# A change to a kernel

A Trainium2 kernel in raw Bass. Each change is traced through the code before it is run; then its result is given, and at the end why.

## The inputs

From the reference program:

~~~python
kernel_name = 'mk_conv_seq_d2_conv_nhwc64_r4_99efa2'
~~~

The reference program's inputs, by name, type and shape:

~~~text
x: float32 [4, 64, 64, 16]
L0_conv_g1: float32 [16]
L0_conv_b1: float32 [16]
L0_conv_g2: float32 [16]
L0_conv_b2: float32 [16]
L0_conv_w_te: float32 [16, 32]
L0_conv_b_te: float32 [32]
L0_conv_w_fc: float32 [64, 64]
L0_conv_b_fc: float32 [64]
L0_conv_w_tp: float32 [32, 16]
L0_conv_b_tp: float32 [16]
L0_conv_w_fe: float32 [16, 32]
L0_conv_b_fe: float32 [32]
L0_conv_w_dw: float32 [3, 3, 1, 32]
L0_conv_b_dw: float32 [32]
L0_conv_w_fp: float32 [32, 16]
L0_conv_b_fp: float32 [16]
L1_conv_w_hidden: float32 [16, 192]
L1_conv_w_qkv: float32 [3, 3, 192, 192]
L1_conv_w_out: float32 [64, 16]
L1_conv_ln1_scale: float32 [16]
L1_conv_ln1_bias: float32 [16]
L1_conv_ln2_scale: float32 [64]
L1_conv_ln2_bias: float32 [64]
~~~

## The kernel

This version passes the check below. Parts that the changes do not touch are left out, as marked.

~~~python
from contextlib import ExitStack
import numpy as np
import concourse.bass as bass
from concourse import mybir
F32, BF16 = mybir.dt.float32, mybir.dt.bfloat16
ACT = mybir.ActivationFunctionType
ALU = mybir.AluOpType
AX = mybir.AxisListType
P = 128
NB, S, C = 4, 64, 16
G2 = NB // 2
H0 = 32
U = S // 2 + 1
S2 = S + 2
HID = 192
CH = HID // 3
# ... lines 17 to 20 left out
FULL = P // C
# ... lines 22 to 27 left out
WJ = NX + 2
KW = WJ * C + WJ
WARM = 7
FPN = 96
# ... lines 32 to 44 left out
WTS, NWTS = columns(("teT", NB * C), ("te", H0), ("fc", 4 * H0), ("fc2", 4 * H0), ("vecs", len(VECS)), ("tp", 2 * C), ("fe", H0),
                    ("bfe", H0), ("dw", 3 * NX * H0), ("wfp", FPN), ("wo", 2 * C), ("b_tp", C), ("b_fp", C), ("hid", 2 * H0))
def constants():
# ... lines 48 to 84 left out
    put("ident", np.eye(P))
# ... lines 86 to 90 left out
    pr, pc = np.meshgrid(np.arange(8), np.arange(8), indexing="ij")
    ang = lambda f: 2 * np.pi * (f[0] * pr + f[1] * pc).ravel() / 8
    fr, fi, ir, ii = (np.zeros((32, 64)) for _ in range(4))
    for s, f in enumerate(slots):
        fr[s], fi[s] = np.cos(ang(f)), -np.sin(ang(f))
        ir[s], ii[s] = 2 * np.cos(ang(f)) / 64, -2 * np.sin(ang(f)) / 64
    for s, (f, h) in enumerate(((real[0], real[1]), (real[2], real[3])), start=len(slots)):
# ... lines 98 to 101 left out
    put("fq", np.tile(np.concatenate([fr, fi, fr, fi]).T, (2, 1)))
    put("fk", np.tile(np.concatenate([fr, fi, fi, fr]).T, (2, 1)))
    pair = (np.arange(32) >= len(slots))[:, None]
    put("inv4", np.concatenate([ir, np.where(pair, ii, -ir), np.where(pair, 0, ii), np.where(pair, 0, ii)]))
# ... lines 106 to 114 left out
def laid_out(i):
# ... lines 116 to 126 left out
    for n, v in enumerate(VECS):
# ... lines 128 to 132 left out
    for h in range(2):
        put("wo", i["L1_conv_w_out"], CH * h, C * h)
    put("fe", i["L0_conv_w_fe"])
    put("bfe", i["L0_conv_b_fe"][None])
    for dy in range(3):
        for xx in range(NX):
            for dx in range(3):
                j = xx + dx
                for row, n in ((j * C, C), (WJ * C + j, 1)):
                    put("dw", np.broadcast_to(i["L0_conv_w_dw"][dy, dx], (n, H0)), row, H0 * (NX * dy + xx))
    put("b_tp", np.broadcast_to(i["L0_conv_b_tp"], (P, C)))
    put("b_fp", np.broadcast_to(i["L0_conv_b_fp"], (P, C)))
    for q in range(2):
        put("hid", i["L1_conv_w_hidden"][:, 96 * q:96 * q + 96].T, at=H0 * q)
    wq = i["L1_conv_w_qkv"].transpose(2, 1, 0, 3).reshape(2, HID // 2, TAPS * HID).transpose(1, 0, 2)
    norm2 = np.concatenate([np.broadcast_to(i["L1_conv_" + v], (P, CH)) for v in ("ln2_scale", "ln2_bias")], 1)
    return w, np.ascontiguousarray(wq), np.ascontiguousarray(norm2)
def two_blocks(nc, x, weights, wqkv, first, more, taps, ones_rows, norm2, out):
    with ExitStack() as ctx:
        def sb(name, shape, dtype=F32):
            return ctx.enter_context(nc.sbuf_tensor(name, shape, dtype))
        def sem(name):
            return ctx.enter_context(nc.semaphore(name))
        psum = ctx.enter_context(nc.psum_tensor("psum", [P, 8 * 512], F32))
        bank = [psum[:, 512 * i:512 * i + 512] for i in range(8)]
        padded = nc.dram_tensor("padded", (SLOTS, C, NB, 8 * S2), F32, kind="Internal").ap()
        parts = nc.dram_tensor("parts", (NB, 8, 3, C, 8 * S2), BF16, kind="Internal").ap()
        kf, km, kt, wt = sb("kf", [P, NFIRST]), sb("km", [P, NMORE]), sb("kt", [C, NTAPC]), sb("wt", [P, NWTS])
        def const(name, rows=P):
            for place, k in ((FIRST, kf), (MORE, km), (TAPC, kt), (WTS, wt)):
                if name in place:
                    lo, hi = place[name]
                    return k[0:min(rows, k.shape[0]), lo:hi]
        def vec(name, rows=P):
            n = WTS["vecs"][0] + VECS.index(name)
            return wt[0:rows, n:n + 1]
        xt = sb("xt", [P, G2, S, C])
        x1 = sb("x1", [P, G2, S, C])
        x2 = sb("x2", [P, G2, S, C])
# ... lines 172 to 197 left out
        wq = sb("wq", [HID // 2, 2, TAPS, HID])
        wfold = x2[:, 0, :, :].rearrange("p x c -> p (x c)")[:, 0:2 * HID]
        w9 = sb("w9", [C, 2, HID])
        w9s = sb("w9s", [C, 3, HID], BF16)
        wc = sb("wc", [P, HID])
        wc9 = sb("wc9", [P, HID], BF16)
        tr9 = sb("tr9", [P, 2, 3, 10, S2], BF16)
        eps = sb("eps", [P, 2 + 10])
        tile = sb("tile", [P, 2, 4, P])
        tile9 = sb("tile9", [P, 2, 4, P // 2])
        tile9_bf = tile9[:, :, :, :].rearrange("p i t n -> p (i t n)").bitcast(BF16).rearrange("p (i t n) -> p i t n", i=2, t=4)
        ln2 = sb("ln2", [P, 2, CH])
# ... lines 210 to 217 stand in the diff
        qkv = [a.rearrange("p (e t n) -> p e t n", e=2, t=4) for a in
               (spec[:, 0:8 * HID], spec[:, 8 * HID:16 * HID], flat(sq)[:, 0:8 * HID], flat(x1)[:, 0:8 * HID])]
        fin = flat(sq)[:, 8 * HID:8 * HID + 512].rearrange("p (i n) -> p i n", i=2)
        ot = xt
        ld_x0, ld_x1, ld_first, ld_more, ld_taps, ld_w, ld_q, ld_ones = map(
            sem, "ld_x0 ld_x1 ld_first ld_more ld_taps ld_w ld_q ld_ones".split())
        ready0, zero9, tr_zero = sem("ready0"), sem("zero9"), sem("tr_zero")
        smix_done, te_mm, dw_w_mm, wc_mm, wfold_ready, w9_ready, w9_split, wc_ld = map(
            sem, "smix_done te_mm dw_w_mm wc_mm wfold_ready w9_ready w9_split wc_ld".split())
# ... lines 227 to 234 left out
        dw_mm, gelu2, fp_mm, x2_done = sem("dw_mm"), sem("gelu2"), sem("fp_mm"), sem("x2_done")
        tr_mm, tr_ev = sem("tr_mm"), sem("tr_ev")
# ... lines 237 to 239 left out
        im_ld = [[sem(f"im_ld{b2}{th}") for th in range(2)] for b2 in range(2)]
        tiled, qkv_mm, qkv_ev = sem("tiled"), sem("qkv_mm"), sem("qkv_ev")
        f_mm, k_ev, prod, o_mm = sem("f_mm"), sem("k_ev"), sem("prod"), sem("o_mm")
        o_centred, o_squared, o_var, o_sd, o_norm, gated = map(sem, "o_centred o_squared o_var o_sd o_norm gated".split())
        yt_mm, yt_ev, pj_mm, pj_ev, out_add, out_st = map(sem, "yt_mm yt_ev pj_mm pj_ev out_add out_st".split())
        ld_n2, gated_last, tiled9 = sem("ld_n2"), sem("gated_last"), sem("tiled9")
        block = ctx.enter_context(nc.Block())
        def spans(n):
            return slice(512 * n, min(512 * n + 512, UV))
# ... lines 249 to 252 left out
        def f1_evac(copy, j):
            g, c4 = divmod(j, 4)
            src = f1_bank(j)[:, 0:4 * 2 * U].rearrange("p (c b u) -> p c b u", c=4, b=2)
            return copy(f1[:, :, 2 * g:2 * g + 2, 4 * c4:4 * c4 + 4].rearrange("p u b c -> p c b u"), src)
        def mix_bank(n, turn):
            return bank[(4, 5, 6, 7, 0, 1)[(NB * n + turn) % 6]]
        def w_evac(copy, j):
            g, t4 = divmod(j, 4)
            src = bank[t4][0:WJ * C, :].rearrange("p (t b y) -> p t b y", t=4, b=2)
            return copy(uw[0:WJ * C, 4 * t4:4 * t4 + 4, 2 * g:2 * g + 2, 1:S + 1], src)
        def xs(h):
            return slice(S // 2 * h, S // 2 * (h + 1))
# ... lines 265 to 268 left out
        def part_of(i, b2):
            return tr9[:, b2, i, 1:9, 1:S + 1]
        def left_of(g, b2):
            return xc[:, g].rearrange("p x c -> p (x c)").rearrange("p (b t y) -> p b t y", b=2, t=8)[:, b2]
# ... lines 273 to 276 left out
        def where(n):
            j, r = divmod(n, 4)
            w, b2 = divmod(j, 2)
            return w // 2, w % 2, b2, r // 2, r % 2
        def chunk_landed(engine, n):
            g, th, b2, _, _ = where(n)
            if n % 4 == 0:
                engine.wait_ge(im_ld[b2][th], 16 * CHUNK_LOADS * (g + 1))
        def gather_into(copy, dst, src, e, n):
            g, th, b2, p, yh = where(n)
            for h in range(2):
# ... lines 288 to 293 stand in the diff
            return w // 2, slice(x0, x0 + 16)
        def unit_after(i):
            return 2 * (i // 4) + i % 4 - 2 if i >= 0 and i % 4 >= 2 else None
# ... lines 297 to 303 stand in the diff
        @block.sync
        def _(sp_):
            xin = x.rearrange("(g b) y x c -> g (b y) x c", g=G2)
            sp_.dma_start(xt[:, 0], xin[0]).then_inc(ld_x0, 16)
            sp_.dma_start(xt[:, 1], xin[1]).then_inc(ld_x1, 16)
            sp_.dma_start(km[:, :], more).then_inc(ld_more, 16)
            sp_.dma_start(wq[:, :, :, :].rearrange("p q t n -> p q (t n)"), wqkv).then_inc(ld_q, 16)
            sp_.dma_start(ln2[:, :, :].rearrange("p i c -> p (i c)"), norm2).then_inc(ld_n2, 16)
            sp_.wait_ge(wfold_ready, 1)
            for t in range(FULL):
                j, e = divmod(t, 2)
                dx, dy = divmod(t, 3)
                row = GROUPS[dy][0] + C * dx
                sp_.dma_start(wc[row:row + C, :], wfold[32 * j:32 * j + C, HID * e:HID * e + HID]).then_inc(wc_ld, 16)
            sp_.wait_ge(w9_split, 1)
            for r, (_, part) in enumerate(SPLIT):
                sp_.dma_start(wc9[C * r:C * r + C, :], w9s[:, part, :]).then_inc(wc_ld, 16)
            sp_.wait_ge(m2_mm, 5)
            sp_.dma_start(uw[WJ * C:KW, :, :, :].rearrange("p t b y -> p (t b y)"), ones_rows).then_inc(ld_ones, 16)
            def store_padded(g):
                sp_.wait_ge(tr_ev, 2 * (g + 1))
# ... lines 325 to 333 left out
            def load_taps(b, th, done):
# ... lines 335 to 338 left out
                for dy, (row, n) in enumerate(GROUPS):
                    dst = ui[row:row + n, 1 - b % 2].rearrange("p x t y -> p x (t y)")[:, :, at:at + w]
                    src = bass.AP(padded.tensor, slots[0:1, b, dy + at:dy + at + w].offset, [[NB * 8 * S2, n], [C * NB * 8 * S2, 8], [1, w]])
                    sp_.dma_start(dst, src).then_inc(done, 16)
            def load_last(b, th, done):
# ... lines 344 to 346 left out
                rows = parts[b].rearrange("s i c n -> (i c) s n")
                for row, n in GROUPS:
                    dst = ui9[row:row + n, 1 - b % 2].rearrange("p x t y -> p x (t y)")
                    sp_.dma_start(dst[:, :, at:at + w], rows[0:n, :, 2 + at:2 + at + w]).then_inc(done, 16)
            def load_chunk(g, th, b2):
                load_taps(2 * g + b2, th, im_ld[b2][th])
                load_last(2 * g + b2, th, im_ld[b2][th])
# ... lines 354 to 359 left out
            for b2 in range(2):
                load_chunk(0, 1, b2)
# ... lines 362 to 364 left out
            for th in range(2):
                for b2 in range(2):
                    sp_.wait_ge(tiled, 8 * th + 4 * b2 + 4)
                    sp_.wait_ge(tiled9, 8 * th + 4 * b2 + 4)
                    load_chunk(1, th, b2)
            ov = out.rearrange("(g b) y x c -> g (b y) x c", g=G2)
            for u in range(8):
                g, cols = unit_cols(u)
                sp_.wait_ge(out_add, u + 1)
                sp_.dma_start(ov[g, :, cols, :], ot[:, g, cols, :]).then_inc(out_st, 16)
            sp_.wait_ge(out_st, 16 * 8)
        @block.gpsimd
        def _(pool):
# ... lines 378 to 383 left out
            pool.tensor_scalar(smix[:, :], const("mask"), vec("g1"), None, ALU.mult).then_inc(smix_done, 1)
            pool.memset(tr[:, :, :, :, :], 0.0).then_inc(tr_zero, 1)
            pool.memset(tr9[:, :, :, :, :], 0.0).then_inc(zero9, 1)
            def per_channel(name):
                return const(name).rearrange("p (a c) -> p a c", a=1).broadcast_to([P, S // 2, C])
# ... lines 389 to 393 left out
            def split(left, a, part, signal):
                pool_link(pool.tensor_copy(part[0], a))
                pool_link(pool.tensor_tensor(left, a, part[0], ALU.subtract))
                pool_link(pool.tensor_copy(part[1], left))
                pool.tensor_tensor(part[2], left, part[1], ALU.subtract).then_inc(signal, 1)
            pool.wait_ge(w9_ready, 1)
            split(w9[:, 1, :], w9[:, 0, :], [w9s[:, i, :] for i in range(3)], w9_split)
            for g in range(G2):
                for h in range(2):
                    pool.wait_ge(centred, half_no(0, g, h))
                    pool.tensor_tensor(xt[:, g, xs(h)], xt[:, g, xs(h)], per_channel("b_tp"), ALU.add).then_inc(xb_done, 1)
            pool.wait_ge(m2_mm, 5)
            pool.memset(uw[0:WJ * C, :, :, 0:S2:S2 - 1], 0.0).then_inc(uw_zero, 1)
            for g in range(G2):
                for h in range(2):
                    pool.wait_ge(centred, half_no(1, g, h))
                    pool.tensor_tensor(x1[:, g, xs(h)], x1[:, g, xs(h)], per_channel("b_fp"), ALU.add).then_inc(x1b_done, 1)
            def along(i):
                return ln2[:, i:i + 1, :].broadcast_to([P, 8, CH])
            pool.wait_ge(ld_n2, 16)
            for i in range(15):
                y = oc[:, i % 3].rearrange("p (t c) -> p t c", t=8)
                pool.wait_ge(o_norm, i + 1)
                pool_link(pool.tensor_tensor(y, y, along(0), ALU.mult))
                pool_link(pool.tensor_tensor(y, y, along(1), ALU.add))
                pool.tensor_tensor(y, y, v_of(i), ALU.mult).then_inc(gated, 1)
        @block.scalar
        def _(act):
# ... lines 422 to 428 left out
            def square(k, g, halves=(0, 1)):
                for h in halves:
                    act.wait_ge(centred, half_no(k, g, h))
                    act.activation(sq[:, g, xs(h)], xc[:, g, xs(h)], ACT.Square).then_inc(squared, 1)
# ... lines 433 to 437 left out
            def part(g, i, b2):
                if i == 0:
                    act.wait_ge(zero9, 1)
                    act.wait_ge(tr_ev, 2 * g + 2)
                    if g == 1:
                        act.wait_ge(st9_dma[b2], 16 * PART_STORES)
                    act.copy(part_of(0, b2), tr[:, g, b2, 1:9, 1:S + 1]).then_inc(part_act, 1)
                else:
                    act.wait_ge(part_dve, 4 * g + b2 + 1)
                    act.copy(part_of(1, b2), left_of(g, b2)).then_inc(part_act, 1)
# ... lines 448 to 453 left out
            for j in (1, 3):
                act.wait_ge(f1_mm, j + 1)
                f1_evac(act.copy, j).then_inc(f1_act, 1)
            act.wait_ge(ld_w, 16)
            act.wait_ge(ld_taps, 16)
            act.activation(feg[:, :], const("fe", C), ACT.Copy, scale=vec("g2", C)).then_inc(fe_ready, 1)
            act.activation(brep[:, :], const("onessel", C), ACT.Copy, scale=vec("b2", C)).then_inc(fe_ready, 1)
            act.wait_ge(ld_first, 16)
            act.activation(wmix2[:, :], const("tp"), ACT.Copy, scale=const("sign")).then_inc(mix_ready, 1)
# ... lines 463 to 471 left out
            for j in (5, 7):
                act.wait_ge(f1_mm, j + 1)
                f1_evac(act.copy, j).then_inc(f1_act, 1)
            act.wait_ge(wc_mm, 1)
            act.copy(w9[:, 0, :], bank[5][0:C, 0:HID]).then_inc(w9_ready, 1)
            act.copy(wfold[:, :], bank[6][:, 0:2 * HID]).then_inc(wfold_ready, 1)
            load_table(ACT.Gelu)
            for n in range(5):
                w = spans(n).stop - spans(n).start
                for turn, b in enumerate(QUADS):
# ... lines 482 to 486 left out
            for j in (1, 2, 3):
                act.wait_ge(i1_mm, j + 1)
                act.copy(yy[:, j].rearrange("p q x -> p (q x)"), bank[j][:, :]).then_inc(i1_act, 1)
# ... lines 490 to 492 left out
            for h in range(2):
                for j in (2 * h, 2 * h + 1):
                    act.wait_ge(w_mm, j + 1)
                    w_evac(act.copy, j).then_inc(w_act, 1)
                square(1, 1, (h,))
            deviation(1, 1)
            for g in range(G2):
                load_table(ACT.Gelu)
                for j in range(4 * g, 4 * g + 4):
                    if j == 5:
                        part(0, 0, 0)
                        part(0, 0, 1)
                        part(0, 1, 0)
                    if j == 6:
                        part(0, 1, 1)
# ... lines 508 to 517 left out
                square(2, g, (0,))
                if g == 0:
                    for j in (4, 5):
                        act.wait_ge(w_mm, j + 1)
                        w_evac(act.copy, j).then_inc(w_act, 1)
                square(2, g, (1,))
                deviation(2, g)
            def gather9(n):
                chunk_landed(act, n)
# ... lines 527 to 574 stand in the diff
            def link(ins_):
                ins_.then_inc(chain, 1)
                done[0] += 1
                dve.wait_ge(chain, done[0])
            def bc(a):
                return a.rearrange("p (x a) -> p x a", a=1).broadcast_to([P, S // 2, C])
            def centre(g, h, src):
                link(dve.tensor_reduce(out=st[:, g, 0, xs(h)], in_=src[:, g, xs(h)], axis=AX.X, op=ALU.add))
                dve.scalar_tensor_tensor(out=xc[:, g, xs(h)], in0=bc(st[:, g, 0, xs(h)]), scalar=-1.0 / C, in1=src[:, g, xs(h)],
                                         op0=ALU.mult, op1=ALU.add).then_inc(centred, 1)
            def variance(k, g):
                for h in range(2):
                    dve.wait_ge(squared, half_no(k, g, h))
                    dve.tensor_reduce(out=st[:, g, 1, xs(h)], in_=sq[:, g, xs(h)], axis=AX.X, op=ALU.add).then_inc(var_sum, 1)
            def normalise(k, g, dst):
                for h in range(2):
                    dve.wait_ge(sd_done, half_no(k, g, h))
                    link(dve.reciprocal(st[:, g, 3, xs(h)], st[:, g, 2, xs(h)]))
                    dve.tensor_tensor(dst[:, xs(h)], xc[:, g, xs(h)], bc(st[:, g, 3, xs(h)]), ALU.mult).then_inc(z_done, 1)
            def split(g, i):
                dve.wait_ge(tr_mm, 2 * g + 2)
                for b2 in range(2):
                    dve.wait_ge(part_act, 4 * g + 2 * i + b2 + 1)
                    if i == 0:
                        dve.tensor_tensor(left_of(g, b2), tr[:, g, b2, 1:9, 1:S + 1], part_of(0, b2), ALU.subtract).then_inc(part_dve, 1)
                    else:
                        dve.tensor_tensor(part_of(2, b2), left_of(g, b2), part_of(1, b2), ALU.subtract).then_inc(part_dve, 1)
            def bordered(g):
                for i in range(2):
                    dve.wait_ge(tr_mm, 2 * g + i + 1)
                    dve.tensor_scalar(tr[:, g, :, 1 + 4 * i:5 + 4 * i, 1:S + 1], tr_bank(g, i)[:, :].rearrange("p (t b y) -> p b t y", t=4, b=2),
                                      vec("ln1_scale"), vec("ln1_bias"), ALU.mult, ALU.add).then_inc(tr_ev, 1)
# ... lines 607 to 634 left out
            dve.tensor_tensor(wdw[:, :, :, :].rearrange("p a b h -> p (a b) h"), const("dw", KW).rearrange("p (a h) -> p a h", h=H0),
                              bank[6][0:KW, 0:H0].rearrange("p (a h) -> p a h", a=1).broadcast_to([KW, 3 * NX, H0]), ALU.mult).then_inc(wdw_ready, 1)
            for g in range(G2):
                dve.wait_ge(xb_done, 2 * g + 2)
                for xh in range(2):
                    j = 2 * g + xh
                    cols = slice(32 * xh, 32 * xh + 32)
                    dve.wait_ge(i2_mm, j + 1)
                    o = dve.tensor_tensor(x1[:, g, cols, :], x1_bank(j)[:, :].rearrange("p (c x) -> p x c", c=C),
                                          xt[:, g, cols, :], ALU.add)
# ... lines 645 to 652 left out
            for g in range(G2):
                for j in range(4 * g, 4 * g + 4):
# ... lines 655 to 661 left out
                    dve.tensor_tensor(tx(x2), bank[j][:, 0:4 * FPN].rearrange("p (t n) -> p t n", t=4)[:, :, 0:NX * C],
                                      tx(x1), ALU.add).then_inc(x2_done, 1)
                    if j % 2 == 1:
                        dve.wait_ge(x2_done, j + 1)
                        centre(g, t4 // 2, x2)
                variance(2, g)
                normalise(2, g, xc[:, g])
                if g == 0:
                    dve.wait_ge(tr_zero, 1)
                    bordered(0)
                    for i in range(2):
                        dve.wait_ge(w_mm, 7 + i)
                        w_evac(dve.tensor_copy, 6 + i).then_inc(w_dve, 1)
                        split(0, i)
            def gather(n):
                chunk_landed(dve, n)
                if n >= 2:
                    dve.wait_ge(qkv_mm, n - 1)
                gather_into(dve.tensor_copy, tile, ui, 8, n).then_inc(tiled, 1)
            def groups(a):
# ... lines 682 to 734 stand in the diff
            def keep_warm(times, a, free=6, cols=512):
                for _ in range(times):
                    mm(bank[free][:, 0:cols], a[:, 0:P], a[:, 0:cols], start=True, stop=True)
            pe.wait_ge(ready0, 3)
            keep_warm(WARM, ht[:, U:U + 8, :].rearrange("p u n -> p (u n)"))
            pe.wait_ge(ld_w, 16)
            fc = const("fc", H0).rearrange("h (r n) -> h r n", r=2)
            for r in range(2):
                mm(bank[7][64 * r:64 * r + 64, 0:2 * H0], const("teT", H0), fc[:, r, :], start=True, stop=True)
            mm(bank[7][0:H0, 64:65], const("te", C), vec("b1", C), start=True, stop=True).then_inc(te_mm, 1)
            def depthwise_weights():
                pe.wait_ge(ld_taps, 16)
                pe.wait_ge(fe_ready, 2)
                mm(bank[6][0:KW, 0:H0], const("rep", C), feg[:, :], start=True, stop=False)
                mm(bank[6][0:KW, 0:H0], brep[:, :], const("fe", C), start=False, stop=False)
                mm(bank[6][0:KW, 0:H0], const("one1", 1), const("bfe", 1), start=False, stop=True).then_inc(dw_w_mm, 1)
            def conv_weights():
                pe.wait_ge(ld_q, 16)
                hid = const("hid", HID // 2).rearrange("p (q n) -> p q n", q=2)
                for j in range(4):
                    for q in range(2):
                        mm(bank[6][32 * j:32 * j + 32, 0:2 * HID], hid[:, q, :], wq[:, q, 2 * j:2 * j + 2, :].rearrange("p t n -> p (t n)"),
                           start=(q == 0), stop=(q == 1))
                for q in range(2):
                    last = mm(bank[5][0:32, 0:HID], hid[:, q, :], wq[:, q, FULL, :], start=(q == 0), stop=(q == 1))
                last.then_inc(wc_mm, 1)
            pe.wait_ge(ld_first, 16)
            for j in range(8):
                g, c4 = divmod(j, 4)
# ... lines 764 to 772 left out
                for c in range(4):
                    for r, name in enumerate(("f1c", "f1s")):
                        last = mm(f1_bank(j)[64 * r:64 * r + 64, 2 * U * c:2 * U * (c + 1)], planes(g)[:, 4 * c4 + c, :], const(name),
                                  start=True, stop=True)
                last.then_inc(f1_mm, 1)
# ... lines 778 to 780 left out
            for n in range(5):
                for u in range(8 * n, min(8 * n + 8, U)):
                    for r, name in enumerate(("dre", "dim")):
                        last = mm(bank[n][64 * r:64 * r + 64, S * (u % 8):S * (u % 8) + S],
                                  f1[:, u].rearrange("p b c -> p (b c)"), const(name), start=True, stop=True)
                last.then_inc(f2_mm, 1)
            def ht_step(m):
# ... lines 788 to 790 left out
                for u in range(8 * m, min(8 * m + 8, U)):
                    for r, name in enumerate(("selre", "selim") if u < U - 1 else ("nselim", "selre")):
                        last = mm(bank[3][64 * r:64 * r + 64, S * (u % 8):S * (u % 8) + S],
                                  hc[:, S * u:S * u + S], const(name), start=True, stop=True)
                last.then_inc(ht_mm, 1)
            def mix2(n):
# ... lines 797 to 800 left out
                for b in range(NB):
                    last = mm(bank[2][H0 * b:H0 * b + H0, 0:w], wmix2[:, :], gl[:, n % 2, b, 0:w], start=True, stop=True)
                last.then_inc(m2_mm, 1)
# ... lines 804 to 806 left out
            def mix1(n, again):
                w = spans(n).stop - spans(n).start
                for turn, b in enumerate(QUADS):
                    r = turn // 2 if not again else 1 - turn // 2
                    rows = slice(64 * r + 32 * (b // 2), 64 * r + 32 * (b // 2) + 32)
# ... lines 812 to 814 left out
                    last = mm(mix_bank(n, turn)[:, 0:w], wmix1[rows, b].rearrange("p s n -> p (s n)"), sp[rows, spans(n)],
                              start=(n > 0 and not again), stop=again, skip_group_check=(n == 0))
                    if again:
                        last.then_inc(m1_mm, 1)
                if not again:
                    last.then_inc(m1_half, 1)
            pe.wait_ge(f2_ev, 5)
            for turn in range(NB):
                last = mm(mix_bank(0, turn)[:, 0:1], const("fc2", H0), hb[:, 1:2], start=True, stop=True)
            last.then_inc(m1_half, 1)
# ... lines 825 to 839 left out
            def inverse_x(g):
                for j in range(2 * g, 2 * g + 2):
                    for c in range(8):
                        for b2 in range(2):
                            col = C * (2 * g + b2) + 8 * (j % 2) + c
                            for part in range(2):
                                at = 64 * b2 + 32 * part
                                last = mm(bank[j][at:at + 32, S * c:S * c + S], ht[:, part:part + 32, col],
                                          const("ev")[:, S * part:S * part + S], start=True, stop=True)
                    last.then_inc(i1_mm, 1)
            def inverse_y(g):
                pe.wait_ge(i1_dve, 1)
                pe.wait_ge(i1_act, 1 + 2 * g)
                for j in range(2 * g, 2 * g + 2):
                    cols = slice(32 * (j % 2), 32 * (j % 2) + 32)
                    src = yy[:, 2 * g:2 * g + 2, :, cols].rearrange("p j q x -> p (j q) x")
                    mm(x1_bank(j)[:, :], const("e2"), src, start=True, stop=True).then_inc(i2_mm, 1)
# ... lines 857 to 862 left out
            def windows(g):
                pe.wait_ge(z_done, half_no(1, g, 1))
                for t4 in range(4):
                    if g == 1:
                        pe.wait_ge(x2_done, t4 + 1)
                    for t in range(4):
                        x0 = NX * (4 * t4 + t)
                        last = pe.transpose(bank[t4][0:WJ * C, P * t:P * t + P], zp[:, g, x0:x0 + WJ, :].rearrange("p x c -> p (x c)"),
                                            const("ident"))
                    last.then_inc(w_mm, 1)
            def depthwise(j):
                g, t4 = divmod(j, 4)
# ... lines 875 to 883 left out
                for dy in range(3):
                    last = mm(bank[4 + t4][:, :], wdw[:, dy].rearrange("p x h -> p (x h)"), uw[0:KW, 4 * t4:4 * t4 + 4, 2 * g:2 * g + 2, dy:dy + S],
                              start=(dy == 0), stop=(dy == 2))
                last.then_inc(dw_mm, 1)
            def project(j):
                g, t4 = divmod(j, 4)
                pe.wait_ge(gelu2, j + 1)
                for t in range(4):
                    last = mm(bank[j][:, FPN * t:FPN * (t + 1)], gd[:, 4 * t4 + t, 2 * g:2 * g + 2, :].rearrange("p b y -> p (b y)"),
                              const("wfp"), start=True, stop=True)
                last.then_inc(fp_mm, 1)
            def channel_major(g):
                for i in range(2):
                    pe.wait_ge(z_done, half_no(2, g, i))
                    for t in range(4):
                        x0 = 8 * (4 * i + t)
                        last = pe.transpose(tr_bank(g, i)[:, P * t:P * t + P], xc[:, g, x0:x0 + 8, :].rearrange("p x c -> p (x c)"), const("ident"))
                    last.then_inc(tr_mm, 1)
# ... lines 902 to 915 left out
            depthwise(5)
            depthwise(6)
            project(4)
            depthwise(7)
            for j in range(5, 8):
                project(j)
            keep_warm(5, km, 2)
            pe.wait_ge(x2_done, 8)
            channel_major(1)
# ... lines 925 to 986 stand in the diff
        'L1_conv_ln1_bias', 'L1_conv_ln2_scale', 'L1_conv_ln2_bias']
def kernel(**inputs):
    import concourse.bacc as _bacc
    from concourse.bass_utils import run_bass_kernel_spmd as _run
    nc = _bacc.Bacc("TRN2", target_bir_lowering=False, num_devices=1)
    given = {name: np.asarray(inputs[name]) for name in _INS}
    w, wq, norm2 = laid_out(given)
    first, more, taps, ones = constants()
    arrays = {"x": np.ascontiguousarray(given["x"]), "weights": w, "w_qkv": wq, "first": first, "more": more, "taps": taps, "ones_rows": ones, "norm2": norm2}
# ... lines 996 to 1000 left out
~~~

## The check

Each version is built for the chip and then run in the instruction-level simulator with its race detector on. The run must end, and the outputs must be finite and agree with the reference within bounds. A version can fail by a data race, a semaphore race, a deadlock, NaN or inf, wrong values, a read of memory that it has not written, or a refusal by the build. The simulator fills memory that was never written with NaN and refuses most reads of bytes that still belong to an earlier tile.

## Change 1, to the kernel above

~~~diff
--- before.py
+++ after.py
@@ -210,8 +210,7 @@
         stat = sb("stat", [P, 2, 4, 8])
         flat = lambda a: a[:, :, :, :].rearrange("p g x c -> p (g x c)")
         spare = arena[:, UW:2 * UW]
-        kh = spare[:, 0:1024].rearrange("p (i q n) -> p i q n", i=2, q=2)
-        pr = spare[:, 1024:2048].rearrange("p (i q n) -> p i q n", i=2, q=2)
+        kh, pr = spare[:, 0:1024], spare[:, 1024:2048]
         yt = spare[:, 2048:4096].rearrange("p (i e n) -> p i e n", i=4, e=2)
         oc = flat(zp)[:, 0:3 * 512].rearrange("p (i n) -> p i n", i=3)
         oq = flat(zp)[:, 3 * 512:4 * 512]
@@ -288,6 +287,12 @@
                 a = src[:, 1 - b2, :, 4 * th + 2 * p + h, 4 * e * yh:4 * e * yh + 4 * e].rearrange("p x (t y) -> p t x y", t=4)
                 o = copy(dst[:, n % 2, 2 * h:2 * h + 2].rearrange("p a (q x y) -> p (a q) x y", q=2, x=8), a)
             return o
+        def half_banks(e):
+            return psum[:, 1024 * (1 + e):1024 * (2 + e)].rearrange("p (q s n) -> p q s n", q=2, s=2)
+        def yt_bank(i):
+            return bank[7] if i < 15 else bank[0]
+        def unit_bank(u):
+            return bank[7] if u < 15 else bank[1]
         def unit_cols(u):
             w, p = divmod(u, 2)
             x0 = 32 * (w % 2) + 16 * p
@@ -297,7 +302,7 @@
         def v_of(i):
             return qkv[i % 4][:, :, :, 2 * CH:3 * CH].rearrange("p e t c -> p (e t) c")
         def o_bank(i):
-            return bank[4 + i % 2]
+            return bank[6]
         def gd_of(j):
             g, t4 = divmod(j, 4)
             return gd[:, 4 * t4:4 * t4 + 4, 2 * g:2 * g + 2, :]
@@ -527,48 +532,62 @@
                 if n >= 2:
                     act.wait_ge(qkv_mm, n - 1)
                 gather_into(act.copy, tile9, ui9_pairs, 4, n).then_inc(tiled9, 1)
+            def conv_out(n):
+                act.wait_ge(qkv_mm, n + 1)
+                if n >= 8:
+                    act.wait_ge(gated, n // 2 - 3)
+                act.copy(qkv[n // 2 % 4][:, n % 2].rearrange("p (a t) c -> p a (t c)", a=2),
+                         psum[:, 0:1024].rearrange("p (a n) -> p a n", a=2)[:, :, 0:2 * HID]).then_inc(qkv_ev, 1)
+            def k_half(e):
+                act.wait_ge(f_mm, 16 + e)
+                act.copy(kh[:, 512 * e:512 * e + 512].rearrange("p (q n) -> p q n", q=2), half_banks(e)[:, :, 1, :]).then_inc(k_ev, 1)
+            def squares(i):
+                act.wait_ge(o_centred, i + 1)
+                if i >= 1:
+                    act.wait_ge(o_var, i)
+                act.activation(oq, oc[:, i % 3], ACT.Square).then_inc(o_squared, 1)
             gather9(0)
-            for n in range(32 + 9):
-                if n + 1 < 32:
-                    gather9(n + 1)
-                if n in (6, 7):
-                    for b2 in range(2):
-                        part(1, n - 6, b2)
-                i = (n - 5) // 2
-                if n % 2 == 1 and 0 <= i < 16:
+            for s in range(20):
+                if s < 16:
+                    gather9(2 * s + 1)
+                    conv_out(2 * s)
+                if 1 <= s < 16:
+                    if s >= 2:
+                        squares(s - 2)
+                        act.wait_ge(prod, s - 1)
+                    act.wait_ge(f_mm, s)
+                    act.copy(kh, psum[:, 2048:3072]).then_inc(k_ev, 1)
+                if s == 16:
+                    act.wait_ge(prod, 15)
+                    k_half(0)
+                    squares(14)
+                    k_half(1)
+                if s == 17:
+                    squares(15)
+                i = s - 2
+                if 0 <= i < 16:
                     act.wait_ge(o_var, i + 1)
                     act.activation(stat[:, i % 2, 2, :], stat[:, i % 2, 1, :], ACT.Sqrt, bias=eps[:, 1:2], scale=1.0 / CH).then_inc(o_sd, 1)
-                i = (n - 8) // 2
-                if n % 2 == 0 and 0 <= i < 16:
-                    act.wait_ge(yt_mm, i + 1)
-                    if i >= 4:
-                        act.wait_ge(pj_mm, unit_after(i - 2 if i % 4 < 2 else i - 4) + 1)
-                    act.copy(yt[:, i % 4].rearrange("p e n -> p (e n)"), bank[6][:, :]).then_inc(yt_ev, 1)
-                if n < 32:
-                    act.wait_ge(qkv_mm, n + 1)
-                    if n >= 8:
-                        act.wait_ge(gated, n // 2 - 3)
-                    act.copy(qkv[n // 2 % 4][:, n % 2].rearrange("p (a t) c -> p a (t c)", a=2),
-                             psum[:, 0:1024].rearrange("p (a n) -> p a n", a=2)[:, :, 0:2 * HID]).then_inc(qkv_ev, 1)
-                m = n - 1
-                if 0 <= m < 32:
-                    act.wait_ge(f_mm, m + 1)
-                    if m >= 2:
-                        act.wait_ge(prod, m - 1)
-                    act.copy(kh[:, m % 2], psum[:, 1024:2048].rearrange("p (q n) -> p q n", q=2)[:, :, 256:512]).then_inc(k_ev, 1)
-                i = (n - 4) // 2
-                if n % 2 == 0 and 0 <= i < 16:
-                    act.wait_ge(o_centred, i + 1)
-                    if i >= 1:
-                        act.wait_ge(o_var, i)
-                    act.activation(oq, oc[:, i % 3], ACT.Square).then_inc(o_squared, 1)
-                u = unit_after((n - 9) // 2)
-                if n % 2 == 1 and u is not None:
+                if s in (2, 3):
+                    for b2 in range(2):
+                        part(1, s - 2, b2)
+                u = unit_after(s - 4)
+                if u is not None:
                     act.wait_ge(pj_mm, u + 1)
                     if u >= 1:
                         act.wait_ge(out_add, u)
                     act.copy(fin[:, 0].rearrange("p (x s y) -> p x s y", x=8, s=4),
-                             bank[7][:, 0:256].rearrange("p (s x y) -> p x s y", s=4, x=8)).then_inc(pj_ev, 1)
+                             unit_bank(u)[:, 0:256].rearrange("p (s x y) -> p x s y", s=4, x=8)).then_inc(pj_ev, 1)
+                if s < 15:
+                    gather9(2 * s + 2)
+                if s < 16:
+                    conv_out(2 * s + 1)
+                i = s - 3
+                if 0 <= i < 16:
+                    act.wait_ge(yt_mm, i + 1)
+                    if i >= 4:
+                        act.wait_ge(pj_mm, unit_after(i - 2 if i % 4 < 2 else i - 4) + 1)
+                    act.copy(yt[:, i % 4].rearrange("p e n -> p (e n)"), yt_bank(i)[:, :]).then_inc(yt_ev, 1)
         @block.vector
         def _(dve):
             done = [0]
@@ -682,53 +701,67 @@
                 return a.rearrange("p (t c) -> p t c", t=8)
             def per_group(a):
                 return a.rearrange("p (t a) -> p t a", a=1).broadcast_to([P, 8, CH])
+            def centre_pair(i):
+                dve.wait_ge(o_mm, i + 1 if i < 15 else 17)
+                if i >= 3:
+                    dve.wait_ge(yt_mm, i - 2)
+                link(dve.tensor_reduce(out=stat[:, i % 2, 0, :], in_=groups(o_bank(i)), axis=AX.X, op=ALU.add))
+                dve.scalar_tensor_tensor(out=groups(oc[:, i % 3]), in0=per_group(stat[:, i % 2, 0, :]), scalar=-1.0 / CH, in1=groups(o_bank(i)),
+                                         op0=ALU.mult, op1=ALU.add).then_inc(o_centred, 1)
+            def variance_pair(i):
+                dve.wait_ge(o_squared, i + 1)
+                dve.tensor_reduce(out=stat[:, i % 2, 1, :], in_=groups(oq), axis=AX.X, op=ALU.add).then_inc(o_var, 1)
+            def normalise_pair(i):
+                y, s = groups(oc[:, i % 3]), stat[:, i % 2]
+                dve.wait_ge(o_sd, i + 1)
+                link(dve.reciprocal(s[:, 3, :], s[:, 2, :]))
+                dve.tensor_tensor(y, y, per_group(s[:, 3, :]), ALU.mult).then_inc(o_norm, 1)
+                if i == 15:
+                    dve.wait_ge(o_norm, 16)
+                    for j, op in ((0, ALU.mult), (1, ALU.add)):
+                        link(dve.tensor_tensor(y, y, ln2[:, j:j + 1, :].broadcast_to([P, 8, CH]), op))
+                    dve.tensor_tensor(y, y, v_of(i), ALU.mult).then_inc(gated_last, 1)
+            def product_half(e):
+                dve.wait_ge(k_ev, 16 + e)
+                dve.tensor_tensor(pr[:, 512 * e:512 * e + 512].rearrange("p (q n) -> p q n", q=2), half_banks(e)[:, :, 0, :],
+                                  kh[:, 512 * e:512 * e + 512].rearrange("p (q n) -> p q n", q=2), ALU.mult).then_inc(prod, 1)
+            def finish(u):
+                g, cols = unit_cols(u)
+                res = lambda a: a[:, g, cols, :].rearrange("p (h x) c -> p x h c", h=2)
+                dve.wait_ge(pj_ev, u + 1)
+                link(dve.transpose(fin[:, 1], fin[:, 0]))
+                dve.tensor_tensor(res(ot), fin[:, 1].rearrange("p (x h c) -> p x h c", x=8, h=2), res(x2), ALU.add).then_inc(out_add, 1)
             gather(0)
-            for n in range(32 + 11):
-                if n == 7:
+            for s in range(20):
+                if 2 <= s < 18:
+                    centre_pair(s - 2)
+                if s == 16:
+                    dve.wait_ge(o_mm, 15)
+                    product_half(0)
+                    product_half(1)
+                if s < 16:
+                    gather(2 * s + 1)
+                if s == 0:
+                    bordered(1)
+                if 2 <= s < 18:
+                    variance_pair(s - 2)
+                if s == 3:
                     for i in range(2):
                         split(1, i)
-                if n + 1 < 32:
-                    gather(n + 1)
-                if n == 0:
-                    bordered(1)
-                i = (n - 5) // 2
-                if n % 2 == 1 and 0 <= i < 16:
-                    y, s = groups(oc[:, i % 3]), stat[:, i % 2]
-                    dve.wait_ge(o_sd, i + 1)
-                    link(dve.reciprocal(s[:, 3, :], s[:, 2, :]))
-                    o = dve.tensor_tensor(y, y, per_group(s[:, 3, :]), ALU.mult)
-                    o.then_inc(o_norm, 1)
-                    if i == 15:
-                        dve.wait_ge(o_norm, 16)
-                        for j, op in ((0, ALU.mult), (1, ALU.add)):
-                            link(dve.tensor_tensor(y, y, ln2[:, j:j + 1, :].broadcast_to([P, 8, CH]), op))
-                        dve.tensor_tensor(y, y, v_of(i), ALU.mult).then_inc(gated_last, 1)
-                m = n - 1
-                if 0 <= m < 32:
-                    dve.wait_ge(k_ev, m + 1)
-                    if m >= 2:
-                        dve.wait_ge(o_mm, m - 1)
-                    dve.tensor_tensor(pr[:, m % 2], psum[:, 1024:2048].rearrange("p (q n) -> p q n", q=2)[:, :, 0:256],
-                                      kh[:, m % 2], ALU.mult).then_inc(prod, 1)
-                i = (n - 4) // 2
-                if n % 2 == 0 and 0 <= i < 16:
-                    dve.wait_ge(o_squared, i + 1)
-                    dve.tensor_reduce(out=stat[:, i % 2, 1, :], in_=groups(oq), axis=AX.X, op=ALU.add).then_inc(o_var, 1)
-                i = (n - 3) // 2
-                if n % 2 == 1 and 0 <= i < 16:
-                    dve.wait_ge(o_mm, 2 * i + 2)
-                    if i >= 3:
-                        dve.wait_ge(yt_mm, i - 2)
-                    link(dve.tensor_reduce(out=stat[:, i % 2, 0, :], in_=groups(o_bank(i)), axis=AX.X, op=ALU.add))
-                    dve.scalar_tensor_tensor(out=groups(oc[:, i % 3]), in0=per_group(stat[:, i % 2, 0, :]), scalar=-1.0 / CH, in1=groups(o_bank(i)),
-                                             op0=ALU.mult, op1=ALU.add).then_inc(o_centred, 1)
-                u = unit_after((n - 10) // 2)
-                if n % 2 == 0 and u is not None:
-                    g, cols = unit_cols(u)
-                    res = lambda a: a[:, g, cols, :].rearrange("p (h x) c -> p x h c", h=2)
-                    dve.wait_ge(pj_ev, u + 1)
-                    link(dve.transpose(fin[:, 1], fin[:, 0]))
-                    dve.tensor_tensor(res(ot), fin[:, 1].rearrange("p (x h c) -> p x h c", x=8, h=2), res(x2), ALU.add).then_inc(out_add, 1)
+                if s == 16:
+                    normalise_pair(14)
+                if s < 15:
+                    gather(2 * s + 2)
+                if 1 <= s < 16:
+                    dve.wait_ge(k_ev, s)
+                    if s >= 2:
+                        dve.wait_ge(o_mm, s - 1)
+                    dve.tensor_tensor(pr, psum[:, 1024:2048], kh, ALU.mult).then_inc(prod, 1)
+                if 2 <= s < 18 and s != 16:
+                    normalise_pair(s - 2)
+                u = unit_after(s - 4)
+                if u is not None:
+                    finish(u)
         @block.tensor
         def _(pe):
             mm = pe.matmul
@@ -925,62 +958,96 @@
             keep_warm(1, km, 2)
             pe.wait_ge(tr_ev, 2)
             pe.wait_ge(wc_ld, 16 * (FULL + len(SPLIT)))
-            for n in range(32 + 9):
-                if n < 32:
-                    pe.wait_ge(tiled, n + 1)
-                    pe.wait_ge(tiled9, n + 1)
-                    if n >= 1:
-                        pe.wait_ge(qkv_ev, n)
-                    for a in range(2):
-                        for h in range(2):
-                            dst = bank[a][:, HID * h:HID * h + HID]
-                            mm(dst, tile[:, n % 2, 2 * h + a, :], wc[:, :], start=True, stop=False)
-                            last = mm(dst, tile9_bf[:, n % 2, 2 * h + a, :], wc9[:, :], start=False, stop=True)
-                    last.then_inc(qkv_mm, 1)
-                m = n - 1
-                if 0 <= m < 32:
-                    pe.wait_ge(qkv_ev, m + 1)
-                    if m >= 1:
-                        pe.wait_ge(prod, m)
-                    for part, name in enumerate(("fq", "fk")):
-                        for q in range(2):
-                            rows = slice(64 * q, 64 * q + 64)
-                            last = mm(bank[2 + q][:, 256 * part:256 * part + 256], const(name)[rows],
-                                      qkv[m // 2 % 4][rows, m % 2, :, CH * part:CH * part + CH], start=True, stop=True)
-                    last.then_inc(f_mm, 1)
-                m = n - 2
-                if 0 <= m < 32:
-                    i, e = divmod(m, 2)
-                    pe.wait_ge(prod, m + 1)
-                    if e == 0 and i >= 2:
-                        pe.wait_ge(o_centred, i - 1)
+            def conv(n):
+                pe.wait_ge(tiled, n + 1)
+                pe.wait_ge(tiled9, n + 1)
+                if n >= 1:
+                    pe.wait_ge(qkv_ev, n)
+                for a in range(2):
+                    for h in range(2):
+                        dst = bank[a][:, HID * h:HID * h + HID]
+                        mm(dst, tile[:, n % 2, 2 * h + a, :], wc[:, :], start=True, stop=False)
+                        last = mm(dst, tile9_bf[:, n % 2, 2 * h + a, :], wc9[:, :], start=False, stop=True)
+                last.then_inc(qkv_mm, 1)
+            def forward(i):
+                pe.wait_ge(qkv_ev, 2 * i + 2)
+                if i == 0:
+                    pe.wait_ge(x2_done, 8)
+                else:
+                    pe.wait_ge(prod, i)
+                for part, name in enumerate(("fq", "fk")):
                     for q in range(2):
-                        last = mm(o_bank(i)[64 * q:64 * q + 64, 256 * e:256 * e + 256], const("inv4"), pr[:, m % 2, q, :], start=True, stop=True)
-                    last.then_inc(o_mm, 1)
-                i = (n - 7) // 2
-                if n % 2 == 1 and 0 <= i < 16:
-                    if i == 0:
-                        pe.wait_ge(tr_ev, 4)
-                    else:
-                        pe.wait_ge(yt_ev, i)
-                    if i < 15:
-                        pe.wait_ge(gated, i + 1)
-                    else:
-                        pe.wait_ge(gated_last, 1)
-                    for t in range(4):
-                        last = pe.transpose(bank[6][:, P * t:P * t + P], oc[:, i % 3, P * t:P * t + P], const("ident"))
-                    last.then_inc(yt_mm, 1)
-                u = unit_after((n - 8) // 2)
-                if n % 2 == 0 and u is not None:
-                    w, p = divmod(u, 2)
-                    pe.wait_ge(yt_ev, (n - 8) // 2 + 1)
-                    if u >= 1:
-                        pe.wait_ge(pj_ev, u)
-                    for b2 in range(2):
-                        for e in range(2):
-                            q = 2 * b2 + e
-                            last = mm(bank[7][32 * q:32 * q + 32, 0:256], const("wo"), yt[:, 2 * b2 + p, e, :], start=True, stop=True)
-                    last.then_inc(pj_mm, 1)
+                        rows = slice(64 * q, 64 * q + 64)
+                        src = qkv[i % 4][rows, :, :, CH * part:CH * part + CH].rearrange("p e t c -> p (e t) c")
+                        last = mm(bank[2 + 2 * part + q][:, :], const(name)[rows], src, start=True, stop=True)
+                last.then_inc(f_mm, 1)
+            def forward_half(e):
+                pe.wait_ge(qkv_ev, 31 + e)
+                pe.wait_ge(prod, 15)
+                for part, name in enumerate(("fq", "fk")):
+                    for q in range(2):
+                        rows = slice(64 * q, 64 * q + 64)
+                        last = mm(half_banks(e)[:, q, part, :], const(name)[rows], qkv[3][rows, e, :, CH * part:CH * part + CH], start=True, stop=True)
+                last.then_inc(f_mm, 1)
+            def inverse(i):
+                pe.wait_ge(prod, i + 1)
+                if i == 0:
+                    pe.wait_ge(tr_ev, 4)
+                else:
+                    pe.wait_ge(o_centred, i)
+                for q in range(2):
+                    last = mm(o_bank(i)[64 * q:64 * q + 64, :], const("inv4"), pr[:, 512 * q:512 * q + 512], start=True, stop=True)
+                last.then_inc(o_mm, 1)
+            def inverse_half(e):
+                pe.wait_ge(prod, 16 + e)
+                pe.wait_ge(o_centred, 15)
+                for q in range(2):
+                    last = mm(o_bank(15)[64 * q:64 * q + 64, 256 * e:256 * e + 256], const("inv4"), pr[:, 512 * e + 256 * q:512 * e + 256 * q + 256],
+                              start=True, stop=True)
+                last.then_inc(o_mm, 1)
+            def pixel_minor(i):
+                if i == 0:
+                    pe.wait_ge(tr_ev, 4)
+                else:
+                    pe.wait_ge(yt_ev, i)
+                    if unit_after(i - 1) is not None:
+                        pe.wait_ge(pj_ev, unit_after(i - 1) + 1)
+                if i < 15:
+                    pe.wait_ge(gated, i + 1)
+                else:
+                    pe.wait_ge(gated_last, 1)
+                for t in range(4):
+                    last = pe.transpose(yt_bank(i)[:, P * t:P * t + P], oc[:, i % 3, P * t:P * t + P], const("ident"))
+                last.then_inc(yt_mm, 1)
+            def to_output(u, i):
+                w, p = divmod(u, 2)
+                pe.wait_ge(yt_ev, i + 1)
+                if u >= 1:
+                    pe.wait_ge(pj_ev, u)
+                for b2 in range(2):
+                    for e in range(2):
+                        q = 2 * b2 + e
+                        last = mm(unit_bank(u)[32 * q:32 * q + 32, 0:256], const("wo"), yt[:, 2 * b2 + p, e, :], start=True, stop=True)
+                last.then_inc(pj_mm, 1)
+            for s in range(20):
+                if s < 16:
+                    conv(2 * s)
+                if 1 <= s < 16:
+                    forward(s - 1)
+                if s == 16:
+                    for e in range(2):
+                        forward_half(e)
+                    for e in range(2):
+                        inverse_half(e)
+                u = unit_after(s - 4)
+                if u is not None:
+                    to_output(u, s - 4)
+                if s < 16:
+                    conv(2 * s + 1)
+                if 3 <= s < 19:
+                    pixel_minor(s - 3)
+                if 1 <= s < 16:
+                    inverse(s - 1)
 _INS = ['x', 'L0_conv_g1', 'L0_conv_b1', 'L0_conv_g2', 'L0_conv_b2', 'L0_conv_w_te', 'L0_conv_b_te', 'L0_conv_w_fc',
         'L0_conv_b_fc', 'L0_conv_w_tp', 'L0_conv_b_tp', 'L0_conv_w_fe', 'L0_conv_b_fe', 'L0_conv_w_dw', 'L0_conv_b_dw',
         'L0_conv_w_fp', 'L0_conv_b_fp', 'L1_conv_w_hidden', 'L1_conv_w_qkv', 'L1_conv_w_out', 'L1_conv_ln1_scale',
~~~

### Trace

1. Hunks in order.
 - 210: `kh` and `pr` become flat 1024-column views of the same `spare` bytes.
 - 288: adds `half_banks(e)` (banks 2,3 for e=0; 4,5 for e=1), `yt_bank` (7, or 0 for i=15) and `unit_bank`.
 - 297: `o_bank` moves from banks 4/5 to bank 6.
 - 527 (ScalarE): the loop of 41 trips over chunks becomes 20 trips over pairs; `f_mm`, `k_ev` and `prod` now count pairs, with two halves for pair 15.
 - 682 (VectorE): the same regrouping into functions; waits on `o_mm`, `k_ev`, `pj_ev`.
 - 925 (TensorE): `conv`, `forward`, `inverse`, half forms, `pixel_minor`, `to_output`; banks 0 to 7.

2. Layout and legality. `forward(i)` writes `bank[2 + 2 * part + q][:, :]`: q data in banks 2,3, k data in 4,5, 512 columns each in (e t c) order. The moving operand is 8 x 64 = 512 columns from 64 partitions. The `(e t)` merge has strides 4*HID and HID, so it merges, as in `v_of`. `act.copy(kh, psum[:, 2048:3072])` takes banks 4,5. The product multiplies `psum[:, 1024:2048]` by `kh`, column for column, with one PSUM input only. `inverse` reads `pr[:, 512 * q:512 * q + 512]`, which is bank 2+q's product, and writes rows 64q of bank 6, 512 columns. That is the old order 256*e + 64*t + c. All operands are legal.

3. Can two row tiles share a bank? The PSUM page of the Trainium skill says different row tiles may not access one bank at once. In `forward`, q=0 goes to banks 2 and 4, q=1 to 3 and 5. In `forward_half`, `half_banks(e)[:, q, part, :]` gives q its own bank, and its two parts use the same row tile. `inverse` uses full rows with two column tiles, which is allowed. No sharing.

4. `start=True` clears bits, not data. In `forward_half` part 1 follows part 0 in one bank, and in `inverse_half` e=1 follows e=0. Each is a complete one-matmul group, so nothing later accumulates onto lost bits.

5. Counts for the forward path. `forward(0..14)` bring `f_mm` to 15, halves to 16 and 17. ScalarE waits `f_mm, s` for s=1..15, then `16 + e`. `k_ev`: 15, then 16, 17; VectorE waits `s`, then `16 + e`. `prod`: 15, 16, 17; `inverse(i)` waits i+1, `inverse_half(e)` waits `16 + e`. `o_mm`: 15, 16, 17; `centre_pair(15)` waits 17. Every counter has one engine incrementing it.

6. Single buffers now: does anything overwrite `kh`, `pr`, or banks 2 to 5 early? The `kh` copy at s>=2 waits `prod, s - 1`, so product s-2 is finished. The product at s waits `o_mm, s - 1`, so `inverse(s-2)` has read `pr`. `forward(i)` waits `prod, i`; that product waited for `k_ev`, so both the 4,5 read and the 2,3 read are over. Middle trip s=7: `forward(6)` waits prod 6, `kh` waits prod 6, product waits o_mm 6. Ordered.

7. Bank 6: `inverse(i)` waits `o_centred, i`. The increment is on the second reader of the bank and the first reader is linked, so the bank is free. Is its earlier use over? `inverse(0)` waits `tr_ev, 4`, so both evacuations of `bordered(1)` are done. Banks 4 and 5 are first written by `forward(0)` after `x2_done, 8`, which covers the projections read there. The body of `tr_bank` is left out. The old wait on `tr_ev, 4` before bank 6 shows where it matters, but the line itself is not printed.

8. Bank 7 serves both `yt_bank` and `unit_bank` (u is at most 7, so always bank 7). `pixel_minor(i)` waits `yt_ev, i` and, after a unit, `pj_ev, unit_after(i - 1) + 1`. `to_output(u, i)` waits `yt_ev, i + 1`. For i=3: unit 0 is written after yt 2 is copied, then pixel_minor(3) waits pj_ev 1. For i=15, bank 0 is used; `forward_half(1)` waited `qkv_ev` 32, so the last conv read is over.

9. Do the engines deadlock within a trip? First trip: PE conv(0) has tiles 0; ScalarE gather9(1), conv_out(0); VectorE gather(1), bordered(1), gather(2); conv(1) needs `qkv_ev` 1 and tiled 2, both reached. Trip s in the middle: VectorE `centre_pair(s-2)` needs o_mm s-1 from PE trip s-1; ScalarE squares needs that; the `kh` copy needs `forward(s-1)`, which needs qkv_ev 2s from trip s-1. Variance needs squares; product needs k_ev s; `inverse(s-1)` closes PE's trip. ScalarE's pj copy needs `to_output`, which PE issues before conv(2s+1); its yt_ev s-3 came in ScalarE trip s-1. `pixel_minor(s-3)` needs gated s-2, from normalise in trip s-1. No cycle.

10. Trip 3 is special: VectorE `split(1, 1)` waits part_act 7,8, given by ScalarE `part(1,1,*)` at s=3, which waits part_dve 5,6 from `split(1,0)`. The latter needs part_act 5,6 from ScalarE at s=2. ScalarE reaches the s=3 call after o_var 2, and VectorE issues `variance_pair(1)` before the splits. It closes. `part(1, 0, b2)` waits st9_dma, whose store had to precede the loads consumed by gather9(4) and (5).

11. The tail. s=16: `centre_pair(14)` needs o_mm 15 from PE s=15. ScalarE k_half(0), squares(14), k_half(1); VectorE product_half(0) needs k_ev 16, product_half(1) k_ev 17, reachable because o_centred 15 came first. While ScalarE reads banks 2,3, PE's second half writes 4,5; while VectorE reads 2,3, ScalarE reads 4,5: different banks. `variance_pair(14)` and `normalise_pair(14)` follow, so o_norm 15 reaches GpSimd. s=17: centre 15, squares 15, `gated_last`. s=18: to_output(6,14), pixel_minor(15) waiting pj_ev 7, which ScalarE gives in the same trip. s=19: to_output(7,15) needs yt_ev 16; finish(7) makes out_add 8. The loops end.

12. Remaining buffers. `qkv` slot: `gated, n // 2 - 3` unchanged in meaning; n=30 needs 12. `oc` slot: `yt_mm, i - 2`. `oq`: `o_var, i`. `yt`: slot 0 at i=4 waits pj_mm 1, slot 2 at i=6 likewise. `fin`: `out_add, u`. The `half_banks` product puts q then n into `pr[512e + 256q]`, matching `inverse_half`. Gathers run 0..31 once each, so SP's `tiled` thresholds 4, 8, 12, 16 are met before chunks 16, 20, 24, 28.

13. Forecast. No fault followed from the printed lines. The riskiest new access is `forward(0)` writing banks 4 and 5, closed for the projections by `pe.wait_ge(x2_done, 8)`. The residue is the unseen `tr_bank`: if the second group's transposes sat in bank 4 or 5 a PSUM race would follow. Next is the shared bank 7, closed by `pe.wait_ge(pj_ev, unit_after(i - 1) + 1)`. A pass is expected.

Verdict before the run: it passes the check (chance of passing: 87 in 100).

### Result

The version passed the check. It also gave the right result on a Trainium2 chip.

## Why change 1 passed

A near version deadlocked:

~~~text
DeadlockException: Deadlock detected!
simulate(): machine quiescent with 23 timeline(s) still parked — deadlock:
  core 0 I-1184: parked on SemWait { wait: SyncWait { sync_type: semaphore, id: 167, ant_name: Some("part_act"), wait_mode: sem_ge_imm, wait_value: Some(7), wait_reg: None }, receive_overhead_ns: 7 }
  core 0 I-130: parked on SemWait { wait: SyncWait { sync_type: semaphore, id: 168, ant_name: Some("part_dve"), wait_mode: sem_ge_imm, wait_value: Some(7), wait_reg: None }, receive_overhead_ns: 0 }
[cut]
~~~

From that version to this one:

~~~diff
--- before.py
+++ after.py
@@ -744,9 +744,9 @@
                 if s == 0:
                     bordered(1)
+                if 2 <= s < 18:
+                    variance_pair(s - 2)
                 if s == 3:
                     for i in range(2):
                         split(1, i)
-                if 2 <= s < 18:
-                    variance_pair(s - 2)
                 if s == 16:
                     normalise_pair(14)
~~~

The easiest break is trip `s == 3`, where ScalarE and VectorE wait on each other several times. ScalarE's Sqrt for `i = 1` does `act.wait_ge(o_var, 2)` and stands ahead of `part(1, s - 2, b2)`, here `part(1, 1, b2)`. Those calls raise `part_act` to 7 and 8. VectorE's `split(1, 1)` waits for them. So `variance_pair(1)`, which brings `o_var` to 2, must be issued before `split(1, 1)`. The call `variance_pair(s - 2)` above `if s == 3:` does that.

The near version has the splits first. VectorE then stops at `part_act` 7, as the message shows for `I-1184`. `variance_pair(1)` sits behind it, so ScalarE likely never passes `o_var` 2 and never issues the copy; ScalarE's own entry is cut. The other parked entry wants `part_dve` 7, which only `split(1, 1)` gives; its waiter is in left-out lines, likely the store of the parts.

The rule comes from the code: each engine's queue is in order, so a wait must not stand ahead of the instruction that another engine needs in order to satisfy it.

The trace in hindsight. The forecast was right. Step 10 decided it: it names `o_var` 2 and says VectorE "issues `variance_pair(1)` before the splits", exactly the order that the near version reverses.
On step 10's "the loads consumed by gather9(4) and (5)": by `where(n)`, b2=0 is first waited for at `gather9(0)` and b2=1 at `gather9(4)`. The store before those loads is in left-out lines.
Step 13 is false on "a PSUM race would follow": `forward(0)` comes after `conv(2)`, which waits `tiled` 3 from `gather(2)`, and VectorE issues that after `bordered(1)` in its FIFO.
Step 7 left the unprinted `tr_bank` as a doubt, which these waits settle for banks 4 and 5; the passing run in the simulator and the right result on the chip agree.

To carry over. When per-chunk loops on several engines are regrouped into larger trips, list for each special trip the order of waits and increments on both engines, and check that no engine waits ahead of the instruction whose increment its partner needs first.
